# A change to a kernel

A Trainium2 kernel in raw Bass. Each change is traced through the code before it is run; then its result is given, and at the end why.

## The inputs

From the reference program:

~~~python
kernel_name = 'mk_gnn_resnorm_d4_gnn_r32_7d5563'
~~~

The reference program's inputs, by name, type and shape:

~~~text
x: float32 [128, 512]
src: int32 [4096]
dst: int32 [4096]
edge_attr_64: float32 [4096, 64]
L0_gnn_Wq: float32 [512, 512]
L0_gnn_bq: float32 [512]
L0_gnn_Wk: float32 [512, 512]
L0_gnn_bk: float32 [512]
L0_gnn_Wv: float32 [512, 512]
L0_gnn_bv: float32 [512]
L0_gnn_Wo: float32 [512, 512]
L0_gnn_bo: float32 [512]
L0_gnn_W1: float32 [512, 1024]
L0_gnn_b1: float32 [1024]
L0_gnn_W2: float32 [1024, 512]
L0_gnn_b2: float32 [512]
L0_gnn_g1: float32 [512]
L0_gnn_be1: float32 [512]
L0_gnn_g2: float32 [512]
L0_gnn_be2: float32 [512]
L1_gnn_W1: float32 [1088, 512]
L1_gnn_b1: float32 [512]
L1_gnn_W2: float32 [512, 512]
L1_gnn_b2: float32 [512]
L1_gnn_W3: float32 [1024, 512]
L1_gnn_b3: float32 [512]
L1_gnn_W4: float32 [512, 512]
L1_gnn_b4: float32 [512]
L1_gnn_gamma: float32 [512]
L1_gnn_beta: float32 [512]
L2_gnn_W1: float32 [512, 128]
L2_gnn_b1: float32 [128]
L2_gnn_W2: float32 [128, 512]
L2_gnn_b2: float32 [512]
L3_gnn_W_self: float32 [512, 512]
L3_gnn_W_neigh: float32 [512, 512]
L3_gnn_bias: float32 [512]
L3_gnn_gamma: float32 [512]
L3_gnn_beta: float32 [512]
~~~

## The kernel

This version passes the check below. Parts that the changes do not touch are left out, as marked.

~~~python
import concourse.bass as bass
from concourse import mybir
from contextlib import ExitStack
F32 = mybir.dt.float32
F32R = mybir.dt.float32r
BF16 = mybir.dt.bfloat16
I32 = mybir.dt.int32
ALU = mybir.AluOpType
ACT = mybir.ActivationFunctionType
AX = mybir.AxisListType
P = 128
N = 128
D = 512
KC = D // P
E = 4096
ET = E // P
EDIM = 64
HEADS = 8
HEAD = D // HEADS
FF = 2 * D
FC = FF // P
HID2 = 128
EPS = 1e-5
GT = 4
GE = GT * P
G = E // GE
LAG2 = 2
LAG3 = 4
HALF = KC * GE
TINY = 2.0 ** -63
ROWS = ["L0_gnn_bv", "L0_gnn_bo", "L0_gnn_g1", "L0_gnn_be1", "L0_gnn_b2", "L0_gnn_g2", "L0_gnn_be2",
        "L1_gnn_b2", "L1_gnn_b4", "L1_gnn_gamma", "L1_gnn_beta", "L2_gnn_b2",
        "L3_gnn_bias", "L3_gnn_gamma", "L3_gnn_beta"]
COLS = [("L0_gnn_bq", KC), ("L0_gnn_bk", KC), ("L0_gnn_b1", FC), ("L1_gnn_b1", KC), ("L1_gnn_b3", KC)]
def gnn_kernel(nc, a, out):
    ctx = ExitStack()
    with ctx:
        def sb(name, shape, dt=F32):
            return ctx.enter_context(nc.sbuf_tensor(name, shape, dt))
        def sem(name):
            return ctx.enter_context(nc.semaphore(name))
        Z = sb("Z", [P, 2, 2 * HALF])
        T = sb("T", [P, 2 * HALF])
        Dg = sb("Dg", [P, GT, N], F32R)
# ... lines 45 to 50 left out
        xs = sb("xs", [P, D])
        xT = sb("xT", [P, KC, N])
        xw = sb("xw", [P, D])
        y = sb("y", [P, D])
        iota_row = sb("iota_row", [P, P])
        iota_col = sb("iota_col", [P, 1])
        ident = sb("ident", [P, P])
        dcol = sb("dcol", [P, ET], I32)
# ... lines 59 to 68 left out
        tiny = sb("tiny", [P, 1])
        small_n = sb("small_n", [P, 2, N])
        Z0, Z1 = Z[:, 0, :], Z[:, 1, :]
        def chunks(v, k):
            return v.rearrange("p (c n) -> p c n", c=k)
        def stage(*tensors):
            with ExitStack() as st:
                made = []
                for name, words, dt in tensors:
                    t = st.enter_context(nc.sbuf_tensor(name, [P, words], dt))
                    made.append(t[:, :])
            return [t for t, (name, _, _) in zip(made, tensors) if not name.startswith("pad")]
        W = KC * D
# ... lines 82 to 84 left out
        Hhi, Hlo, Mhi, Mlo, W2hi, W2lo, Ahi, Alo, Bhi, Blo, ST, DT, EAT = stage(
            ("Hhi", 2 * W, F32R),
            ("Hlo", 2 * W, F32R),
            ("Mhi", W, F32R), ("Mlo", W, F32R),
            ("W2hi", W, F32R), ("W2lo", W, F32R),
            ("Ahi", D, F32R), ("Alo", D, F32R), ("Bhi", D, F32R), ("Blo", D, F32R),
            ("ST", E, F32R), ("DT", E, F32R),
            ("EAT", E, F32R))
        WsT, WnT, tail, WsR, WnR, W4, G1, G2, W3 = stage(
            ("WsT", W, F32), ("WnT", W, F32), ("tail", 2 * W, F32), ("pad1", 5 * W, F32),
            ("WsR", W, F32), ("WnR", W, F32), ("W4", W, F32), ("G1", D, F32), ("G2", D, F32),
            ("pad2", 2 * D, F32), ("W3", 2 * W, F32))
        stage_bytes = ctx.enter_context(nc.sbuf_tensor("stages", [P, 15 * W], F32))
        Wq, Wk, Wv, Wo, W4, WsR, WnR, WsT, WnT, G1 = (chunks(w, KC) for w in (Wq, Wk, Wv, Wo, W4, WsR, WnR, WsT, WnT, G1))
        W2hi, W2lo = chunks(W2hi, KC), chunks(W2lo, KC)
        W3 = chunks(W3, 2 * KC)
        Hhi, Hlo = (h.rearrange("p (a k n) -> p a k n", a=2, k=KC) for h in (Hhi, Hlo))
        Mhi, Mlo = chunks(Mhi, GT), chunks(Mlo, GT)
# ... lines 103 to 115 left out
        ffT = chunks(MB[:, 2 * D:4 * D], FC)
        xb = MA[:, D:2 * D]
        xb_late = tail[:, 7 * D:8 * D]
        Wc_raw = y
        idrow = [idrow0[0:1, :], T[0:1, :].bitcast(I32)]
        rowvec8 = chunks(rowvec8[0:1, :], 8)
        rowvec = sb("rowvec", [1, 2, D])
        ux = tail[:, 0:D]
        zu = tail[:, D:2 * D]
        tu = tail[:, 2 * D:3 * D]
        uT = chunks(tail[:, 3 * D:4 * D], KC)
        aggT = chunks(tail[:, 4 * D:5 * D], KC)
        agg_sb = tail[:, 5 * D:6 * D]
        r1g = tail[:, 6 * D + HID2:6 * D + 2 * HID2]
        p1g = tail[:, 6 * D + 2 * HID2:6 * D + 3 * HID2]
        nmT = chunks(tail[:, 7 * D:8 * D], KC)
        bank = [ctx.enter_context(nc.psum_tensor(f"bank{i}", [P, D], F32)) for i in range(8)]
        AGG, ST1, ST2 = bank[0], [bank[1], bank[2], bank[7]], bank[3:7]
        def quarter(b, j):
            return b[:, P * j:P * (j + 1)]
        col = {}
        at = 0
# ... lines 138 to 143 left out
        S = {}
        for name in ("x_in ids_in vecs_in ea_in wq_in wk_in wv_in wo_in f1_in f2_in w1ab_in wc_in w2_in w3_in w4_in g_in ws_in wn_in b1g_in "
                     "out_stored consts ident_ready x_transposed xT_ready cols_done cols_ready q_done k_done v_done "
                     "qk_ready v_ready onehot_bf ct_done ct_read scores_done scores_read s_centred exp_done attn_ready ao_done ao_ready wo_done "
                     "stat_ready rstd_ready nx_ready nT_done nT_ready f1_done ff_ready f2_done "
                     "ids_row bc_ready st_ready ea_hi ea_split ea_T ea_Tready w2_hi w2_split c_split ab_done ab_ready "
                     "graphT_ready graphT_done graph_ready deg_ready dinv_ready "
                     "z1_done z1_read z2_done z2_read sig1 sig2 log1 log2 tanh1 tanh2 h_mul h_hi h_lo m_mul m_hi m_lo m_lo_last m_oh agg_done st1_all "
                     "ux_done ux_ready agg_ready aggT_done aggT_ready u_done zu_ready u_act u_ready o_done "
                     "g0_done g0_ready g1_done g1_ready g2_done g2_ready g3_done nm_done nm_ready l3_done wt_done wt_ready y_final "
                     "dve_chain act_chain pool_chain").split():
            S[name] = sem(name)
        row_in = [sem(f"row_in{i}") for i in range(10)]
        row_out = sem("row_out")
        block = ctx.enter_context(nc.Block())
        def w_view(w):
            return w.rearrange("(c p) n -> p c n", p=P)
        def hop(eng, name):
            n = [0]
            def link(ins):
                n[0] += 1
                ins.then_inc(S[name], 1)
                eng.wait_ge(S[name], n[0])
            return link
        def z1(g):
            return chunks(Z[:, g % 2, 0:HALF], KC)
        def z2(g):
            return chunks(Z[:, g % 2, HALF:], GT)
        def units(g, j=0):
            return KC * g + j + (KC if g else 0)
        T1, T2 = chunks(T[:, 0:HALF], KC), chunks(T[:, HALF:], GT)
        @block.sync
        def _(sp):
            sp.dma_start(xs[:, :], a["x"]).then_inc(S["x_in"], 16)
            sp.dma_start(dcol[:, :], a["dst"].rearrange("(p t) -> p t", p=P)).then_inc(S["ids_in"], 16)
            sp.dma_start(Wq, w_view(a["L0_gnn_Wq"])).then_inc(S["wq_in"], 16)
            sp.wait_ge(S["vecs_in"], 16 * len(COLS))
            sp.dma_start(Wk, w_view(a["L0_gnn_Wk"])).then_inc(S["wk_in"], 16)
            sp.dma_start(ea_raw, a["edge_attr_64"].rearrange("(p t) n -> p t n", p=P)).then_inc(S["ea_in"], 16)
            sp.dma_start(Wv, w_view(a["L0_gnn_Wv"])).then_inc(S["wv_in"], 16)
            sp.dma_start(Wo, w_view(a["L0_gnn_Wo"])).then_inc(S["wo_in"], 16)
            sp.wait_ge(S["bc_ready"], 2)
            sp.dma_start(F1, w_view(a["L0_gnn_W1"])).then_inc(S["f1_in"], 16)
            sp.wait_ge(S["st_ready"], 2)
            sp.dma_start(W1ab, w_view(a["L1_gnn_W1"][0:2 * D, :])).then_inc(S["w1ab_in"], 16)
            sp.wait_ge(S["ea_split"], 1)
            sp.dma_start(W2raw, w_view(a["L1_gnn_W2"])).then_inc(S["w2_in"], 16)
            sp.wait_ge(S["ea_T"], 8)
            sp.dma_start(F2, w_view(a["L0_gnn_W2"])).then_inc(S["f2_in"], 16)
            for i in range(8, 15):
                if i >= 10:
                    sp.wait_ge(row_out, i - 1)
                sp.dma_start(rowvec[0:1, i % 2, :], a[ROWS[i]].rearrange("(o n) -> o n", o=1)).then_inc(row_in[8 + i % 2], 16)
            sp.wait_ge(S["z1_done"], units(G))
            sp.dma_start(W3, w_view(a["L1_gnn_W3"])).then_inc(S["w3_in"], 16)
            sp.dma_start(W4, w_view(a["L1_gnn_W4"])).then_inc(S["w4_in"], 16)
            sp.dma_start(G1, w_view(a["L2_gnn_W1"])).then_inc(S["g_in"], 16)
            sp.dma_start(G2, a["L2_gnn_W2"]).then_inc(S["g_in"], 16)
            sp.dma_start(WsR, w_view(a["L3_gnn_W_self"])).then_inc(S["ws_in"], 16)
            sp.dma_start(WnR, w_view(a["L3_gnn_W_neigh"])).then_inc(S["wn_in"], 16)
            sp.wait_ge(S["y_final"], 1)
            sp.dma_start(out, y[:, :]).then_inc(S["out_stored"], 16)
            sp.wait_ge(S["out_stored"], 16)
        @block.gpsimd
        def _(pool):
            chain = hop(pool, "pool_chain")
            pool.iota(iota_row[:, :], pattern=[[1, P]], base=0, channel_multiplier=0,
                      allow_small_or_imprecise_dtypes=True).then_inc(S["consts"], 1)
            pool.iota(iota_col[:, :], pattern=[[0, 1]], base=0, channel_multiplier=1,
                      allow_small_or_imprecise_dtypes=True).then_inc(S["consts"], 1)
            pool.memset(mhalf[:, :], -0.5).then_inc(S["consts"], 1)
            pool.wait_ge(S["consts"], 3)
            def row(i):
                if i < 8:
                    pool.wait_ge(row_in[i], 16)
                    src = rowvec8[:, i, :]
                else:
                    pool.wait_ge(row_in[8 + i % 2], 16 * (i // 2 - 3))
                    src = rowvec[0:1, i % 2, :]
                pool.partition_broadcast(rows[:, slot[ROWS[i]], :], src).then_inc(row_out, 1)
            def inverse_root(k, src, dst, ready, signal):
                pool.wait_ge(ready, k)
                pool.tensor_tensor(dst, src, mhalf[:, :], ALU.pow).then_inc(signal, 1)
            norms = [0]
            def norm():
                norms[0] += 1
                inverse_root(norms[0], mv[:, 1:2], rstd[:, :], S["stat_ready"], S["rstd_ready"])
            pool.wait_ge(S["ids_row"], 32)
            pool.partition_broadcast(src_bc, idrow[0]).then_inc(S["bc_ready"], 1)
            pool.partition_broadcast(dst_bc, idrow[1]).then_inc(S["bc_ready"], 1)
            row(0)
            pool.wait_ge(S["ea_hi"], 1)
            pool.tensor_tensor(EAs[:, :, EDIM:], ea_raw, EAs[:, :, 0:EDIM], ALU.subtract).then_inc(S["ea_split"], 1)
            for i in range(1, 8):
                row(i)
            inverse_root(1, small[:, 1:2], small[:, 2:3], S["deg_ready"], S["dinv_ready"])
            norm()
            pool.wait_ge(S["w2_hi"], 1)
            pool.tensor_tensor(W2lo[:, :, :], W2raw, W2hi.bitcast(F32), ALU.subtract).then_inc(S["w2_split"], 1)
            norm()
            norm()
            pool.wait_ge(S["nx_ready"], 3)
            for i in range(8, 15):
                row(i)
            def low(dst, z, high, signal):
                pool.tensor_tensor(dst, z, high.bitcast(F32), ALU.subtract).then_inc(signal, 1)
            for s in range(G + LAG2):
                if 1 <= s < G:
                    for h in range(2):
                        pool.wait_ge(S["h_hi"], 2 * s + h + 1)
                        e = slice(GE // 2 * h, GE // 2 * (h + 1))
                        low(Hlo[:, s % 2, :, e], z1(s)[:, :, e], Hhi[:, s % 2, :, e], S["h_lo"])
                if s >= LAG2:
                    g = s - LAG2
                    for h in range(1 if g == G - 1 else 2):
                        pool.wait_ge(S["m_hi"], 2 * g + h + 1)
                        t = slice(GT // 2 * h, GT // 2 * (h + 1))
                        low(Mlo[:, t, :], z2(g)[:, t, :], Mhi[:, t, :], S["m_lo"])
            for _ in range(5):
                norm()
        @block.scalar
        def _(act):
            act.dma_start(scol[:, :], a["src"].rearrange("(p t) -> p t", p=P)).then_inc(S["ids_in"], 16)
            act.dma_start(idrow[1], a["dst"].rearrange("(o n) -> o n", o=1)).then_inc(S["ids_row"], 16)
            act.dma_start(idrow[0], a["src"].rearrange("(o n) -> o n", o=1)).then_inc(S["ids_row"], 16)
            for name, k in COLS:
# ... lines 270 to 275 left out
            def bias_out(dst, src, name, j, func=ACT.Identity):
                return act.activation(dst, src, func, bias=cols[:, col[name] + j:col[name] + j + 1])
# ... lines 278 to 300 left out
            act.wait_ge(S["w2_in"], 16)
            act.activation(W2hi[:, :, :], W2raw, ACT.Copy).then_inc(S["w2_hi"], 1)
            def mish(g1, g2):
                t2 = T1 if g2 == G - 1 else T2
                if g1 is not None:
                    act.wait_ge(S["z1_read"], units(g1 + 1))
                    if g1 >= 1:
                        act.wait_ge(S["h_mul"], 2 * g1)
                    act.activation(T1, z1(g1), ACT.Sigmoid, scale=-1.0).then_inc(S["sig1"], 1)
                if g2 is not None:
                    for h in range(2):
                        act.wait_ge(S["z2_read"], GT * g2 + 2 * (h + 1))
                        if g2 == G - 1:
                            act.wait_ge(S["h_mul"], 2 * G)
                        elif g2 >= 1:
                            act.wait_ge(S["m_mul"], 2 * g2)
                        t = slice(2 * h, 2 * (h + 1))
                        act.activation(t2[:, t, :], z2(g2)[:, t, :], ACT.Sigmoid, scale=-1.0).then_inc(S["sig2"], 1)
                if g1 is not None:
                    act.wait_ge(S["sig1"], g1 + 2)
                    act.activation(T1, T1, ACT.Ln, bias=tiny[:, 0:1]).then_inc(S["log1"], 1)
                if g2 is not None:
                    act.wait_ge(S["sig2"], 2 * (g2 + 1))
                    act.activation(t2, t2, ACT.Ln, bias=tiny[:, 0:1]).then_inc(S["log2"], 1)
                act.preload_act_table_set("sigmoid_and_others")
                if g1 is not None:
                    act.wait_ge(S["log1"], g1 + 2)
                    for h in range(2):
                        e = slice(GE // 2 * h, GE // 2 * (h + 1))
                        act.activation(T1[:, :, e], T1[:, :, e], ACT.Tanh, scale=-1.0).then_inc(S["tanh1"], 1)
                if g2 is not None:
                    act.wait_ge(S["log2"], g2 + 1)
                    for h in range(2):
                        t = slice(2 * h, 2 * (h + 1))
                        act.activation(t2[:, t, :], t2[:, t, :], ACT.Tanh, scale=-1.0).then_inc(S["tanh2"], 1)
            for h in range(2):
                e = slice(GE // 2 * h, GE // 2 * (h + 1))
                act.wait_ge(S["z1_read"], KC * (h + 1))
                act.activation(T1[:, :, e], z1(0)[:, :, e], ACT.Sigmoid, scale=-1.0).then_inc(S["sig1"], 1)
                act.wait_ge(S["sig1"], h + 1)
                act.activation(T1[:, :, e], T1[:, :, e], ACT.Ln, bias=tiny[:, 0:1]).then_inc(S["log1"], 1)
                act.preload_act_table_set("sigmoid_and_others")
                act.wait_ge(S["log1"], h + 1)
                act.activation(T1[:, :, e], T1[:, :, e], ACT.Tanh, scale=-1.0).then_inc(S["tanh1"], 1)
            for g in range(1, G - 1):
                mish(g, g - LAG2 if g >= LAG2 else None)
            mish(G - 1, None)
            for g in range(G - 1 - LAG2, G):
                mish(None, g)
            act.wait_ge(S["zu_ready"], 1)
            act.activation(tu, zu, ACT.Sigmoid, scale=-1.0).then_inc(S["act_chain"], 1)
            act.wait_ge(S["act_chain"], 1)
            act.activation(tu, tu, ACT.Ln, bias=tiny[:, 0:1]).then_inc(S["act_chain"], 1)
            act.wait_ge(S["act_chain"], 2)
            act.activation(tu, tu, ACT.Tanh, scale=-1.0).then_inc(S["u_act"], 1)
        @block.tensor
        def _(pe):
            mm = nc.tensor.matmul
            def transpose4(dst, src, signal):
                for c in range(KC):
                    last = nc.tensor.transpose(quarter(dst, c), src[:, P * c:P * (c + 1)], ident[:, :])
                last.then_inc(signal, 1)
            def nodes_by(dst, lhs, rhs, signal, parts=KC):
                for c in range(parts):
                    last = mm(dst[:, :], lhs[:, c, :], rhs[:, c, :], start=c == 0, stop=c == parts - 1)
                last.then_inc(signal, 1)
            def features_by(dst, j0, js, w, rhs, parts, signal, c0=0):
                for j in js:
                    for c in range(parts):
                        last = mm(quarter(dst, j - j0), w[:, c0 + c, P * j:P * (j + 1)], rhs[:, c, :], start=c == 0, stop=c == parts - 1)
                last.then_inc(signal, 1)
            pe.wait_ge(S["ident_ready"], 1)
            pe.wait_ge(S["x_in"], 16)
            transpose4(bank[1], xs, S["x_transposed"])
            pe.wait_ge(S["vecs_in"], 16 * len(COLS))
            nc.tensor.transpose(bank[7][:, 0:24], vecs[:, :], ident[0:24, 0:24]).then_inc(S["cols_done"], 1)
            pe.wait_ge(S["xT_ready"], 1)
            pe.wait_ge(S["wq_in"], 16)
# ... lines 379 to 393 left out
            def edge_transposes(lo, hi):
                for q in range(lo, hi):
                    if q >= 2:
                        pe.wait_ge(S["ea_Tready"], q - 1)
                    for k in range(4):
                        last = nc.tensor.transpose(quarter(bank[5 + q % 2], k), EAs[:, 4 * q + k, :], ident[:, :])
                    last.then_inc(S["ea_T"], 1)
# ... lines 401 to 432 left out
            pe.wait_ge(S["ab_ready"], 2)
            pe.wait_ge(S["c_split"], 1)
            pe.wait_ge(S["w2_split"], 1)
            def first_layer(g):
                halves = 2 if g == 0 else 1
                width = GE // halves
                for i in range(halves * KC):
                    half, j = i // KC, i % KC
                    edges = slice(GE * g + width * half, GE * g + width * (half + 1))
                    u = units(g) + i
                    if u >= 3:
                        pe.wait_ge(S["z1_read"], u - 2)
                    f = slice(P * j, P * (j + 1))
                    terms = [(Chi, EAT), (Clo, EAT), (Ahi, ST), (Alo, ST), (Bhi, DT), (Blo, DT)]
                    for k, (w, x) in enumerate(terms):
                        if u == 0 and w is Bhi:
                            pe.wait_ge(S["ab_ready"], 4)
                        last = mm(ST1[u % 3][:, 0:width], w[:, f], x[:, edges], start=k == 0, stop=k == len(terms) - 1)
                    last.then_inc(S["z1_done"], 1)
            def second_layer(g, h):
                pe.wait_ge(S["h_lo"], 2 * g + h + 1)
                hh, hl = Hhi[:, g % 2], Hlo[:, g % 2]
                for t in (2 * h, 2 * h + 1):
                    if g >= 1:
                        pe.wait_ge(S["z2_read"], GT * (g - 1) + t + 1)
                    e = slice(P * t, P * (t + 1))
                    for c in range(KC):
                        for i, (x, w) in enumerate([(hh, W2hi), (hh, W2lo), (hl, W2hi)]):
                            last = mm(ST2[t][:, :], x[:, c, e], w[:, c, :], start=c == 0 and i == 0, stop=c == KC - 1 and i == 2)
                    last.then_inc(S["z2_done"], 1)
            def sum_messages(g):
                pe.wait_ge(S["m_oh"], g + 1)
                for t in range(GT):
                    pe.wait_ge(S["m_lo"], 2 * g + (1 if t < GT // 2 or g == G - 1 else 2))
                    if g == G - 1 and t == GT // 2:
                        pe.wait_ge(S["m_lo_last"], 1)
                    mm(AGG[:, :], Dg[:, t, :], Mhi[:, t, :], start=g == 0 and t == 0, stop=False)
                    last = mm(AGG[:, :], Dg[:, t, :], Mlo[:, t, :], start=False, stop=g == G - 1 and t == GT - 1)
                last.then_inc(S["agg_done"], 1)
            def turn(q):
                w = WsR if q < KC else WnR
                if q >= 2:
                    pe.wait_ge(S["wt_ready"], q - 1)
                for k in range(KC):
                    last = nc.tensor.transpose(quarter(bank[3 + q % 2], k), w[:, k, P * (q % KC):P * (q % KC + 1)], ident[:, :])
                last.then_inc(S["wt_done"], 1)
            for s in range(G + LAG2):
                if s < G:
                    first_layer(s)
                if s >= LAG2:
                    second_layer(s - LAG2, 0)
                    if LAG3 <= s <= G:
                        sum_messages(s - LAG3)
                    second_layer(s - LAG2, 1)
            sum_messages(G - 3)
            pe.wait_ge(S["w3_in"], 16)
            pe.wait_ge(S["z1_read"], units(G))
            features_by(bank[7], 0, range(KC), W3, xT, KC, S["ux_done"])
            sum_messages(G - 2)
            pe.wait_ge(S["ws_in"], 16)
            pe.wait_ge(S["wn_in"], 16)
            pe.wait_ge(S["z2_read"], GT * G)
            for q in range(2 * KC):
                turn(q)
            sum_messages(G - 1)
            pe.wait_ge(S["agg_ready"], 1)
            transpose4(bank[1], agg_sb, S["aggT_done"])
            pe.wait_ge(S["aggT_ready"], 1)
            features_by(bank[2], 0, range(KC), W3, aggT, KC, S["u_done"], c0=KC)
            pe.wait_ge(S["u_ready"], 1)
            pe.wait_ge(S["w4_in"], 16)
            nodes_by(bank[5], uT, W4, S["o_done"])
            pe.wait_ge(S["nx_ready"], 5)
            for j in range(KC):
                last = mm(quarter(bank[1], j), xs[:, P * j:P * (j + 1)], Ahat[:, :], start=True, stop=True)
            last.then_inc(S["g0_done"], 1)
            pe.wait_ge(S["g0_ready"], 1)
            pe.wait_ge(S["g_in"], 32)
            for c in range(KC):
                last = mm(bank[3][:, 0:HID2], xT[:, c, :], G1[:, c, :], start=c == 0, stop=c == KC - 1)
            last.then_inc(S["g1_done"], 1)
            pe.wait_ge(S["g1_ready"], 1)
            mm(bank[4][:, 0:N], r1g, Ahat[:, :], start=True, stop=True).then_inc(S["g2_done"], 1)
            pe.wait_ge(S["g2_ready"], 1)
            mm(bank[5][:, :], p1g, G2, start=True, stop=True).then_inc(S["g3_done"], 1)
# ... lines 518 to 530 left out
        def _(dve):
# ... lines 532 to 534 left out
            def norm(src, dst):
                norms[0] += 1
                chain(v.bn_stats(stats[:, :], src))
                chain(v.bn_aggr(mv[:, :], stats[:, :]))
                v.tensor_scalar(mv[:, 1:2], mv[:, 1:2], EPS, None, ALU.add).then_inc(S["stat_ready"], 1)
                dve.wait_ge(S["rstd_ready"], norms[0])
                return v.tensor_scalar(dst, src, mv[:, 0:1], rstd[:, 0:1], ALU.subtract, ALU.mult)
            def norm_gain(src, dst, gain, plus):
                norms[0] += 1
                chain(v.bn_stats(stats[:, :], src))
                chain(v.bn_aggr(mv[:, :], stats[:, :]))
                v.tensor_scalar(mv[:, 1:2], mv[:, 1:2], EPS, None, ALU.add).then_inc(S["stat_ready"], 1)
                chain(v.scalar_tensor_tensor(out=src, in0=src, scalar=mv[:, 0:1], in1=gain, op0=ALU.subtract, op1=ALU.mult))
                dve.wait_ge(S["rstd_ready"], norms[0])
                return v.scalar_tensor_tensor(out=dst, in0=src, scalar=rstd[:, 0:1], in1=plus, op0=ALU.mult, op1=ALU.add)
            def r(name):
                return rows[:, slot[name], :]
# ... lines 552 to 560 left out
            def node_hot(one, ids):
                v.tensor_scalar(one[:, :].rearrange("n (t p) -> n t p", p=P), ids.rearrange("n (p t) -> n t p", p=P),
                                iota_col[:, 0:1], None, ALU.is_equal).then_inc(S["st_ready"], 1)
# ... lines 564 to 627 left out
            def z1_out(g, j):
                dve.wait_ge(S["z1_done"], units(g, j) + 1)
                if j == 0 and g >= 2:
                    dve.wait_ge(S["h_lo"], 2 * (g - 1))
                c = col["L1_gnn_b1"] + j
                v.tensor_scalar(z1(g)[:, j, :], ST1[units(g, j) % 3][:, :], cols[:, c:c + 1], None, ALU.add).then_inc(S["z1_read"], 1)
            def z1_out_half(h, j):
                u = KC * h + j
                dve.wait_ge(S["z1_done"], u + 1)
                c = col["L1_gnn_b1"] + j
                v.tensor_scalar(z1(0)[:, j, GE // 2 * h:GE // 2 * (h + 1)], ST1[u % 3][:, 0:GE // 2], cols[:, c:c + 1], None,
                                ALU.add).then_inc(S["z1_read"], 1)
            def z2_out(g, t):
                dve.wait_ge(S["z2_done"], GT * g + t + 1)
                if t == 0 and g >= 2:
                    dve.wait_ge(S["m_lo"], 2 * (g - 1))
                v.tensor_tensor(z2(g)[:, t, :], ST2[t][:, :], r("L1_gnn_b2"), ALU.add).then_inc(S["z2_read"], 1)
            def h_product(g, h):
                e = slice(GE // 2 * h, GE // 2 * (h + 1))
                dve.wait_ge(S["tanh1"], 2 * g + h + 1)
                v.tensor_tensor(z1(g)[:, :, e], z1(g)[:, :, e], T1[:, :, e], ALU.mult).then_inc(S["h_mul"], 1)
            def h_high(g, h):
                e = slice(GE // 2 * h, GE // 2 * (h + 1))
                dve.wait_ge(S["h_mul"], 2 * g + h + 1)
                if g >= 2:
                    dve.wait_ge(S["z2_done"], GT * (g - 1))
                v.tensor_copy(Hhi[:, g % 2, :, e], z1(g)[:, :, e]).then_inc(S["h_hi"], 1)
                if g == 0:
                    dve.wait_ge(S["h_hi"], h + 1)
                    v.tensor_tensor(Hlo[:, 0, :, e], z1(0)[:, :, e], Hhi[:, 0, :, e].bitcast(F32), ALU.subtract).then_inc(S["h_lo"], 1)
            def m_product(g, h):
                t = slice(2 * h, 2 * (h + 1))
                dve.wait_ge(S["tanh2"], 2 * g + h + 1)
                v.tensor_tensor(z2(g)[:, t, :], z2(g)[:, t, :], (T1 if g == G - 1 else T2)[:, t, :], ALU.mult).then_inc(S["m_mul"], 1)
            def one_hot(g):
                if g >= 1:
                    dve.wait_ge(S["agg_done"], g)
                v.tensor_tensor(Dg[:, :, :], dcol[:, GT * g:GT * (g + 1)].unsqueeze(2).to_broadcast([P, GT, N]),
                                iota_row[:, :].unsqueeze(1).to_broadcast([P, GT, N]), ALU.is_equal).then_inc(S["m_oh"], 1)
            def m_high(g, h):
                t = slice(2 * h, 2 * (h + 1))
                dve.wait_ge(S["m_mul"], 2 * g + h + 1)
                v.tensor_copy(Mhi[:, t, :], z2(g)[:, t, :]).then_inc(S["m_hi"], 1)
                if g == G - 1 and h == 1:
                    dve.wait_ge(S["m_hi"], 2 * g + h + 1)
                    v.tensor_tensor(Mlo[:, t, :], z2(g)[:, t, :], Mhi[:, t, :].bitcast(F32), ALU.subtract).then_inc(S["m_lo_last"], 1)
            for s in range(G + LAG2 + 1):
                gh, g2, gm = s - 1, s - LAG2, s - 1 - LAG2
                if s == 0:
                    for i in range(2 * KC):
                        z1_out_half(i // KC, i % KC)
                elif s < G:
                    for j in range(KC):
                        z1_out(s, j)
                late = s >= G
                if 0 <= gh < G:
                    h_product(gh, 0)
                    h_high(gh, 0)
                if 0 <= g2 < G:
                    z2_out(g2, 0)
                if 0 <= gh < G:
                    h_product(gh, 1)
                    h_high(gh, 1)
                if 0 <= g2 < G:
                    z2_out(g2, 1)
                    if late:
                        z2_out(g2, 2)
                        z2_out(g2, 3)
                if gm >= 0:
                    if gm == G - 1:
                        for q in range(2 * KC):
                            dve.wait_ge(S["wt_done"], q + 1)
                            if q == 0:
                                dve.wait_ge(S["z2_done"], GT * G)
                            v.tensor_copy((WsT if q < KC else WnT)[:, q % KC, :], bank[3 + q % 2][:, :]).then_inc(S["wt_ready"], 1)
                        one_hot(gm)
                    m_product(gm, 0)
                if 0 <= g2 < G and not late:
                    z2_out(g2, 2)
                if gm == G - 1:
                    m_high(gm, 0)
                if gm >= 0:
                    m_product(gm, 1)
                if 0 <= g2 < G and not late:
                    z2_out(g2, 3)
                if gm >= 0:
                    if gm < G - 1:
                        one_hot(gm)
                        m_high(gm, 0)
                    m_high(gm, 1)
            dve.wait_ge(S["ux_done"], 1)
            c = col["L1_gnn_b3"]
            v.tensor_tensor(chunks(ux, KC), bank[7][:, :].rearrange("p (j n) -> p j n", j=KC),
                            cols[:, c:c + KC].unsqueeze(2).to_broadcast([P, KC, N]), ALU.add).then_inc(S["ux_ready"], 1)
            dve.wait_ge(row_out, 15)
            chain(v.tensor_tensor(xw[:, :], xs[:, :], r("L1_gnn_b4"), ALU.add))
            chain(v.tensor_tensor(xb_late, xs[:, :], r("L1_gnn_beta"), ALU.add))
            dve.wait_ge(S["agg_done"], G)
            v.tensor_copy(agg_sb, AGG[:, :]).then_inc(S["agg_ready"], 1)
            dve.wait_ge(S["aggT_done"], 1)
            v.tensor_copy(aggT.rearrange("p c n -> p (c n)"), bank[1][:, :]).then_inc(S["aggT_ready"], 1)
            dve.wait_ge(S["u_done"], 1)
            dve.wait_ge(S["ux_ready"], 1)
            v.tensor_tensor(zu, bank[2][:, :], ux, ALU.add).then_inc(S["zu_ready"], 1)
            dve.wait_ge(S["u_act"], 1)
            v.tensor_tensor(uT.rearrange("p c n -> p (c n)"), zu, tu, ALU.mult).then_inc(S["u_ready"], 1)
            dve.wait_ge(S["o_done"], 1)
            chain(v.tensor_tensor(y[:, :], bank[5][:, :], xw[:, :], ALU.add))
            chain(norm_gain(y[:, :], y[:, :], r("L1_gnn_gamma"), xb_late))
            norm(y[:, :], xs[:, :]).then_inc(S["nx_ready"], 2)
            dve.wait_ge(S["g0_done"], 1)
            v.tensor_copy(xT[:, :, :].rearrange("p c n -> p (c n)"), bank[1][:, :]).then_inc(S["g0_ready"], 1)
# ... lines 740 to 760 left out
def kernel(**inputs):
# ... lines 762 to 767 left out
    for name, value in inputs.items():
        v = np.ascontiguousarray(value)
        arrays[f"in_{name}"] = v
        args[name] = nc.dram_tensor(f"in_{name}", v.shape, mb.dt.from_np(v.dtype), kind="ExternalInput").ap()
    out = nc.dram_tensor("out_0", (N, D), F32, kind="ExternalOutput").ap()
# ... lines 773 to 776 left out
~~~

## The check

Each version is built for the chip and then run in the instruction-level simulator with its race detector on. The run must end, and the outputs must be finite and agree with the reference within bounds. A version can fail by a data race, a semaphore race, a deadlock, NaN or inf, wrong values, a read of memory that it has not written, or a refusal by the build. The simulator fills memory that was never written with NaN and refuses most reads of bytes that still belong to an earlier tile.

## Change 1, to the kernel above

~~~diff
--- before.py
+++ after.py
@@ -28,6 +28,7 @@
 LAG3 = 4
 HALF = KC * GE
 TINY = 2.0 ** -63
+TOP = 2.0 ** 16
 ROWS = ["L0_gnn_bv", "L0_gnn_bo", "L0_gnn_g1", "L0_gnn_be1", "L0_gnn_b2", "L0_gnn_g2", "L0_gnn_be2",
         "L1_gnn_b2", "L1_gnn_b4", "L1_gnn_gamma", "L1_gnn_beta", "L2_gnn_b2",
         "L3_gnn_bias", "L3_gnn_gamma", "L3_gnn_beta"]
@@ -116,6 +117,8 @@
         ffT = chunks(MB[:, 2 * D:4 * D], FC)
         xb = MA[:, D:2 * D]
         xb_late = tail[:, 7 * D:8 * D]
+        Dg6, Dg7 = chunks(y[:, :], GT), chunks(xw[:, :], GT)
+        den = [tail[:, 2 * D:3 * D], tail[:, 3 * D:4 * D]]
         Wc_raw = y
         idrow = [idrow0[0:1, :], T[0:1, :].bitcast(I32)]
         rowvec8 = chunks(rowvec8[0:1, :], 8)
@@ -131,6 +134,7 @@
         nmT = chunks(tail[:, 7 * D:8 * D], KC)
         bank = [ctx.enter_context(nc.psum_tensor(f"bank{i}", [P, D], F32)) for i in range(8)]
         AGG, ST1, ST2 = bank[0], [bank[1], bank[2], bank[7]], bank[3:7]
+        TURN = (bank[3], bank[4], bank[6], bank[0])
         def quarter(b, j):
             return b[:, P * j:P * (j + 1)]
         col = {}
@@ -148,7 +152,7 @@
                      "stat_ready rstd_ready nx_ready nT_done nT_ready f1_done ff_ready f2_done "
                      "ids_row bc_ready st_ready ea_hi ea_split ea_T ea_Tready w2_hi w2_split c_split ab_done ab_ready "
                      "graphT_ready graphT_done graph_ready deg_ready dinv_ready "
-                     "z1_done z1_read z2_done z2_read sig1 sig2 log1 log2 tanh1 tanh2 h_mul h_hi h_lo m_mul m_hi m_lo m_lo_last m_oh agg_done st1_all "
+                     "z1_done z1_read z2_done z2_read sig1 sig2 log1 log2 tanh1 tanh2 h_mul h_hi h_lo m_mul m_hi m_lo m_oh oh_late e_exp e_top e_q e_den e_inv e_zq e_zq_last m_exp agg_done st1_all "
                      "ux_done ux_ready agg_ready aggT_done aggT_ready u_done zu_ready u_act u_ready o_done "
                      "g0_done g0_ready g1_done g1_ready g2_done g2_ready g3_done nm_done nm_ready l3_done wt_done wt_ready y_final "
                      "dve_chain act_chain pool_chain").split():
@@ -255,10 +259,15 @@
                         low(Hlo[:, s % 2, :, e], z1(s)[:, :, e], Hhi[:, s % 2, :, e], S["h_lo"])
                 if s >= LAG2:
                     g = s - LAG2
-                    for h in range(1 if g == G - 1 else 2):
+                    if g >= G - 2:
+                        continue
+                    for h in range(2):
                         pool.wait_ge(S["m_hi"], 2 * g + h + 1)
                         t = slice(GT // 2 * h, GT // 2 * (h + 1))
                         low(Mlo[:, t, :], z2(g)[:, t, :], Mhi[:, t, :], S["m_lo"])
+            for t in range(GT - 1):
+                pool.wait_ge(S["e_q"], t + 1)
+                pool.tensor_tensor(z2(G - 1)[:, t, :], z2(G - 1)[:, t, :], T2[:, t, :], ALU.mult).then_inc(S["e_zq"], 1)
             for _ in range(5):
                 norm()
         @block.scalar
@@ -301,7 +310,6 @@
             act.wait_ge(S["w2_in"], 16)
             act.activation(W2hi[:, :, :], W2raw, ACT.Copy).then_inc(S["w2_hi"], 1)
             def mish(g1, g2):
-                t2 = T1 if g2 == G - 1 else T2
                 if g1 is not None:
                     act.wait_ge(S["z1_read"], units(g1 + 1))
                     if g1 >= 1:
@@ -310,18 +318,16 @@
                 if g2 is not None:
                     for h in range(2):
                         act.wait_ge(S["z2_read"], GT * g2 + 2 * (h + 1))
-                        if g2 == G - 1:
-                            act.wait_ge(S["h_mul"], 2 * G)
-                        elif g2 >= 1:
+                        if g2 >= 1:
                             act.wait_ge(S["m_mul"], 2 * g2)
                         t = slice(2 * h, 2 * (h + 1))
-                        act.activation(t2[:, t, :], z2(g2)[:, t, :], ACT.Sigmoid, scale=-1.0).then_inc(S["sig2"], 1)
+                        act.activation(T2[:, t, :], z2(g2)[:, t, :], ACT.Sigmoid, scale=-1.0).then_inc(S["sig2"], 1)
                 if g1 is not None:
                     act.wait_ge(S["sig1"], g1 + 2)
                     act.activation(T1, T1, ACT.Ln, bias=tiny[:, 0:1]).then_inc(S["log1"], 1)
                 if g2 is not None:
                     act.wait_ge(S["sig2"], 2 * (g2 + 1))
-                    act.activation(t2, t2, ACT.Ln, bias=tiny[:, 0:1]).then_inc(S["log2"], 1)
+                    act.activation(T2, T2, ACT.Ln, bias=tiny[:, 0:1]).then_inc(S["log2"], 1)
                 act.preload_act_table_set("sigmoid_and_others")
                 if g1 is not None:
                     act.wait_ge(S["log1"], g1 + 2)
@@ -332,7 +338,7 @@
                     act.wait_ge(S["log2"], g2 + 1)
                     for h in range(2):
                         t = slice(2 * h, 2 * (h + 1))
-                        act.activation(t2[:, t, :], t2[:, t, :], ACT.Tanh, scale=-1.0).then_inc(S["tanh2"], 1)
+                        act.activation(T2[:, t, :], T2[:, t, :], ACT.Tanh, scale=-1.0).then_inc(S["tanh2"], 1)
             for h in range(2):
                 e = slice(GE // 2 * h, GE // 2 * (h + 1))
                 act.wait_ge(S["z1_read"], KC * (h + 1))
@@ -345,14 +351,33 @@
             for g in range(1, G - 1):
                 mish(g, g - LAG2 if g >= LAG2 else None)
             mish(G - 1, None)
-            for g in range(G - 1 - LAG2, G):
-                mish(None, g)
+            mish(None, G - 3)
+            for h in range(2):
+                act.wait_ge(S["z2_read"], GT * (G - 2) + 2 * (h + 1))
+                act.wait_ge(S["h_mul"], 2 * G)
+                t = slice(2 * h, 2 * (h + 1))
+                act.activation(T1[:, t, :], z2(G - 2)[:, t, :], ACT.Sigmoid, scale=-1.0).then_inc(S["sig2"], 1)
+            act.wait_ge(S["sig2"], 2 * (G - 1))
+            act.activation(T1, T1, ACT.Ln, bias=tiny[:, 0:1]).then_inc(S["log2"], 1)
+            act.preload_act_table_set("exp_and_others")
+            def last_exp(t):
+                act.wait_ge(S["z2_read"], GT * (G - 1) + t + 1)
+                act.wait_ge(S["m_mul"], 2 * (G - 2))
+                act.activation(T2[:, t, :], z2(G - 1)[:, t, :], ACT.Exp).then_inc(S["e_exp"], 1)
+            last_exp(0)
+            act.wait_ge(S["log2"], G - 1)
+            for h in range(2):
+                t = slice(2 * h, 2 * (h + 1))
+                act.activation(T1[:, t, :], T1[:, t, :], ACT.Tanh, scale=-1.0).then_inc(S["tanh2"], 1)
+                last_exp(h + 1)
+            last_exp(3)
             act.wait_ge(S["zu_ready"], 1)
-            act.activation(tu, zu, ACT.Sigmoid, scale=-1.0).then_inc(S["act_chain"], 1)
-            act.wait_ge(S["act_chain"], 1)
-            act.activation(tu, tu, ACT.Ln, bias=tiny[:, 0:1]).then_inc(S["act_chain"], 1)
-            act.wait_ge(S["act_chain"], 2)
-            act.activation(tu, tu, ACT.Tanh, scale=-1.0).then_inc(S["u_act"], 1)
+            act.activation(tu, zu, ACT.Exp).then_inc(S["u_act"], 1)
+            for q in range(2 * KC):
+                if q == 0:
+                    act.wait_ge(S["z2_done"], GT * G)
+                act.wait_ge(S["wt_done"], q + 1)
+                act.activation((WsT if q < KC else WnT)[:, q % KC, :], TURN[q % 4][:, :], ACT.Copy).then_inc(S["wt_ready"], 1)
         @block.tensor
         def _(pe):
             mm = nc.tensor.matmul
@@ -369,6 +394,10 @@
                     for c in range(parts):
                         last = mm(quarter(dst, j - j0), w[:, c0 + c, P * j:P * (j + 1)], rhs[:, c, :], start=c == 0, stop=c == parts - 1)
                 last.then_inc(signal, 1)
+            def keep_warm(n, b):
+                idle = ident[:, :].bitcast(BF16)
+                for _ in range(n):
+                    mm(b[:, :], idle[:, 0:P], idle.unsqueeze(1).to_broadcast([P, 2, 2 * P]), start=True, stop=True)
             pe.wait_ge(S["ident_ready"], 1)
             pe.wait_ge(S["x_in"], 16)
             transpose4(bank[1], xs, S["x_transposed"])
@@ -433,10 +462,10 @@
             pe.wait_ge(S["ab_ready"], 2)
             pe.wait_ge(S["c_split"], 1)
             pe.wait_ge(S["w2_split"], 1)
-            def first_layer(g):
+            def first_layer(g, lo=0, hi=None):
                 halves = 2 if g == 0 else 1
                 width = GE // halves
-                for i in range(halves * KC):
+                for i in range(lo, halves * KC if hi is None else hi):
                     half, j = i // KC, i % KC
                     edges = slice(GE * g + width * half, GE * g + width * (half + 1))
                     u = units(g) + i
@@ -463,51 +492,70 @@
             def sum_messages(g):
                 pe.wait_ge(S["m_oh"], g + 1)
                 for t in range(GT):
-                    pe.wait_ge(S["m_lo"], 2 * g + (1 if t < GT // 2 or g == G - 1 else 2))
-                    if g == G - 1 and t == GT // 2:
-                        pe.wait_ge(S["m_lo_last"], 1)
+                    pe.wait_ge(S["m_lo"], 2 * g + (1 if t < GT // 2 else 2))
                     mm(AGG[:, :], Dg[:, t, :], Mhi[:, t, :], start=g == 0 and t == 0, stop=False)
-                    last = mm(AGG[:, :], Dg[:, t, :], Mlo[:, t, :], start=False, stop=g == G - 1 and t == GT - 1)
+                    last = mm(AGG[:, :], Dg[:, t, :], Mlo[:, t, :], start=False, stop=False)
                 last.then_inc(S["agg_done"], 1)
+            def sum_late(g, t):
+                return mm(AGG[:, :], (Dg6 if g == G - 2 else Dg7)[:, t, :], z2(g)[:, t, :], start=False, stop=g == G - 1 and t == GT - 1)
             def turn(q):
                 w = WsR if q < KC else WnR
-                if q >= 2:
-                    pe.wait_ge(S["wt_ready"], q - 1)
+                if q >= 4:
+                    pe.wait_ge(S["wt_ready"], q - 3)
                 for k in range(KC):
-                    last = nc.tensor.transpose(quarter(bank[3 + q % 2], k), w[:, k, P * (q % KC):P * (q % KC + 1)], ident[:, :])
+                    last = nc.tensor.transpose(quarter(TURN[q % 4], k), w[:, k, P * (q % KC):P * (q % KC + 1)], ident[:, :])
                 last.then_inc(S["wt_done"], 1)
-            for s in range(G + LAG2):
+            first_layer(0)
+            first_layer(1)
+            first_layer(2, 0, 1)
+            second_layer(0, 0)
+            first_layer(2, 1, 2)
+            second_layer(0, 1)
+            first_layer(2, 2, KC)
+            for s in range(LAG2 + 1, G + LAG2):
                 if s < G:
                     first_layer(s)
-                if s >= LAG2:
-                    second_layer(s - LAG2, 0)
-                    if LAG3 <= s <= G:
-                        sum_messages(s - LAG3)
-                    second_layer(s - LAG2, 1)
+                second_layer(s - LAG2, 0)
+                if LAG3 <= s <= G:
+                    sum_messages(s - LAG3)
+                second_layer(s - LAG2, 1)
             sum_messages(G - 3)
             pe.wait_ge(S["w3_in"], 16)
             pe.wait_ge(S["z1_read"], units(G))
-            features_by(bank[7], 0, range(KC), W3, xT, KC, S["ux_done"])
-            sum_messages(G - 2)
-            pe.wait_ge(S["ws_in"], 16)
-            pe.wait_ge(S["wn_in"], 16)
-            pe.wait_ge(S["z2_read"], GT * G)
-            for q in range(2 * KC):
-                turn(q)
-            sum_messages(G - 1)
+            features_by(bank[7], 0, (0, 1), W3, xT, KC, S["ux_done"])
+            pe.wait_ge(S["oh_late"], 2)
+            for t in range(GT):
+                pe.wait_ge(S["m_mul"], 2 * (G - 2) + (1 if t < GT // 2 else 2))
+                sum_late(G - 2, t)
+            for t in range(GT):
+                pe.wait_ge(S["m_exp"], t + 1)
+                last = sum_late(G - 1, t)
+            last.then_inc(S["agg_done"], 1)
+            features_by(bank[7], 0, (2,), W3, xT, KC, S["ux_done"])
             pe.wait_ge(S["agg_ready"], 1)
             transpose4(bank[1], agg_sb, S["aggT_done"])
+            features_by(bank[7], 0, (3,), W3, xT, KC, S["ux_done"])
             pe.wait_ge(S["aggT_ready"], 1)
             features_by(bank[2], 0, range(KC), W3, aggT, KC, S["u_done"], c0=KC)
+            pe.wait_ge(S["ws_in"], 16)
+            pe.wait_ge(S["z2_read"], GT * G)
+            for q in range(KC):
+                turn(q)
+            keep_warm(12, bank[7])
             pe.wait_ge(S["u_ready"], 1)
             pe.wait_ge(S["w4_in"], 16)
             nodes_by(bank[5], uT, W4, S["o_done"])
+            pe.wait_ge(S["wn_in"], 16)
+            for q in range(KC, 2 * KC):
+                turn(q)
+            keep_warm(12, bank[7])
             pe.wait_ge(S["nx_ready"], 5)
             for j in range(KC):
                 last = mm(quarter(bank[1], j), xs[:, P * j:P * (j + 1)], Ahat[:, :], start=True, stop=True)
             last.then_inc(S["g0_done"], 1)
             pe.wait_ge(S["g0_ready"], 1)
             pe.wait_ge(S["g_in"], 32)
+            pe.wait_ge(S["wt_ready"], 2 * KC)
             for c in range(KC):
                 last = mm(bank[3][:, 0:HID2], xT[:, c, :], G1[:, c, :], start=c == 0, stop=c == KC - 1)
             last.then_inc(S["g1_done"], 1)
@@ -658,79 +706,124 @@
             def m_product(g, h):
                 t = slice(2 * h, 2 * (h + 1))
                 dve.wait_ge(S["tanh2"], 2 * g + h + 1)
-                v.tensor_tensor(z2(g)[:, t, :], z2(g)[:, t, :], (T1 if g == G - 1 else T2)[:, t, :], ALU.mult).then_inc(S["m_mul"], 1)
+                v.tensor_tensor(z2(g)[:, t, :], z2(g)[:, t, :], (T1 if g == G - 2 else T2)[:, t, :], ALU.mult).then_inc(S["m_mul"], 1)
             def one_hot(g):
-                if g >= 1:
+                if 1 <= g < G - 2:
                     dve.wait_ge(S["agg_done"], g)
-                v.tensor_tensor(Dg[:, :, :], dcol[:, GT * g:GT * (g + 1)].unsqueeze(2).to_broadcast([P, GT, N]),
-                                iota_row[:, :].unsqueeze(1).to_broadcast([P, GT, N]), ALU.is_equal).then_inc(S["m_oh"], 1)
+                dst, signal = {G - 2: (Dg6, S["oh_late"]), G - 1: (Dg7, S["oh_late"])}.get(g, (Dg[:, :, :], S["m_oh"]))
+                v.tensor_tensor(dst, dcol[:, GT * g:GT * (g + 1)].unsqueeze(2).to_broadcast([P, GT, N]),
+                                iota_row[:, :].unsqueeze(1).to_broadcast([P, GT, N]), ALU.is_equal).then_inc(signal, 1)
             def m_high(g, h):
                 t = slice(2 * h, 2 * (h + 1))
                 dve.wait_ge(S["m_mul"], 2 * g + h + 1)
                 v.tensor_copy(Mhi[:, t, :], z2(g)[:, t, :]).then_inc(S["m_hi"], 1)
-                if g == G - 1 and h == 1:
-                    dve.wait_ge(S["m_hi"], 2 * g + h + 1)
-                    v.tensor_tensor(Mlo[:, t, :], z2(g)[:, t, :], Mhi[:, t, :].bitcast(F32), ALU.subtract).then_inc(S["m_lo_last"], 1)
-            for s in range(G + LAG2 + 1):
+            def h_out(g, h):
+                h_product(g, h)
+                h_high(g, h)
+            for i in range(2 * KC):
+                z1_out_half(i // KC, i % KC)
+            for j in range(3):
+                z1_out(1, j)
+            h_out(0, 0)
+            z1_out(1, 3)
+            h_out(0, 1)
+            z1_out(2, 0)
+            z2_out(0, 0)
+            z2_out(0, 1)
+            z1_out(2, 1)
+            z2_out(0, 2)
+            z2_out(0, 3)
+            z1_out(2, 2)
+            h_out(1, 0)
+            z1_out(2, 3)
+            h_out(1, 1)
+            for s in range(LAG2 + 1, G):
                 gh, g2, gm = s - 1, s - LAG2, s - 1 - LAG2
-                if s == 0:
-                    for i in range(2 * KC):
-                        z1_out_half(i // KC, i % KC)
-                elif s < G:
-                    for j in range(KC):
-                        z1_out(s, j)
-                late = s >= G
-                if 0 <= gh < G:
-                    h_product(gh, 0)
-                    h_high(gh, 0)
-                if 0 <= g2 < G:
-                    z2_out(g2, 0)
-                if 0 <= gh < G:
-                    h_product(gh, 1)
-                    h_high(gh, 1)
-                if 0 <= g2 < G:
-                    z2_out(g2, 1)
-                    if late:
-                        z2_out(g2, 2)
-                        z2_out(g2, 3)
-                if gm >= 0:
-                    if gm == G - 1:
-                        for q in range(2 * KC):
-                            dve.wait_ge(S["wt_done"], q + 1)
-                            if q == 0:
-                                dve.wait_ge(S["z2_done"], GT * G)
-                            v.tensor_copy((WsT if q < KC else WnT)[:, q % KC, :], bank[3 + q % 2][:, :]).then_inc(S["wt_ready"], 1)
-                        one_hot(gm)
-                    m_product(gm, 0)
-                if 0 <= g2 < G and not late:
-                    z2_out(g2, 2)
-                if gm == G - 1:
-                    m_high(gm, 0)
-                if gm >= 0:
-                    m_product(gm, 1)
-                if 0 <= g2 < G and not late:
-                    z2_out(g2, 3)
-                if gm >= 0:
-                    if gm < G - 1:
-                        one_hot(gm)
-                        m_high(gm, 0)
-                    m_high(gm, 1)
-            dve.wait_ge(S["ux_done"], 1)
+                for j in range(KC):
+                    z1_out(s, j)
+                h_out(gh, 0)
+                z2_out(g2, 0)
+                h_out(gh, 1)
+                z2_out(g2, 1)
+                m_product(gm, 0)
+                z2_out(g2, 2)
+                m_product(gm, 1)
+                z2_out(g2, 3)
+                one_hot(gm)
+                m_high(gm, 0)
+                m_high(gm, 1)
+            h_out(G - 1, 0)
+            z2_out(G - 2, 0)
+            h_out(G - 1, 1)
+            for t in range(1, GT):
+                z2_out(G - 2, t)
+            m_product(G - 3, 0)
+            m_product(G - 3, 1)
+            one_hot(G - 3)
+            m_high(G - 3, 0)
+            m_high(G - 3, 1)
+            one_hot(G - 2)
+            one_hot(G - 1)
+            z2_out(G - 1, 0)
+            z2_out(G - 1, 1)
+            def last_tiles(*tiles):
+                for t in tiles:
+                    dve.wait_ge(S["e_exp"], t + 1)
+                    v.tensor_scalar(T2[:, t, :], T2[:, t, :], TOP, None, ALU.min).then_inc(S["e_top"], 1)
+                for t in tiles:
+                    dve.wait_ge(S["e_top"], t + 1)
+                    v.scalar_tensor_tensor(out=T2[:, t, :], in0=T2[:, t, :], scalar=2.0, in1=T2[:, t, :],
+                                           op0=ALU.add, op1=ALU.mult).then_inc(S["e_q"], 1)
+                for t in tiles:
+                    dve.wait_ge(S["e_q"], t + 1)
+                    if t >= 2:
+                        dve.wait_ge(S["m_exp"], t - 1)
+                    v.tensor_scalar(den[t % 2], T2[:, t, :], 2.0, None, ALU.add).then_inc(S["e_den"], 1)
+                    if t == GT - 1:
+                        v.tensor_tensor(z2(G - 1)[:, t, :], z2(G - 1)[:, t, :], T2[:, t, :], ALU.mult).then_inc(S["e_zq_last"], 1)
+                for t in tiles:
+                    dve.wait_ge(S["e_den"], t + 1)
+                    v.reciprocal(den[t % 2], den[t % 2]).then_inc(S["e_inv"], 1)
+            def last_quotients(*tiles):
+                for t in tiles:
+                    dve.wait_ge(S["e_inv"], t + 1)
+                    if t < GT - 1:
+                        dve.wait_ge(S["e_zq"], t + 1)
+                    else:
+                        dve.wait_ge(S["e_zq_last"], 1)
+                    v.tensor_tensor(z2(G - 1)[:, t, :], z2(G - 1)[:, t, :], den[t % 2], ALU.mult).then_inc(S["m_exp"], 1)
+            dve.wait_ge(S["z2_done"], GT * (G - 1))
+            last_tiles(0, 1)
+            z2_out(G - 1, 2)
+            m_product(G - 2, 0)
+            m_product(G - 2, 1)
+            last_quotients(0, 1)
+            z2_out(G - 1, 3)
+            last_tiles(2)
+            last_tiles(3)
+            last_quotients(2, 3)
+            dve.wait_ge(S["agg_done"], G - 1)
+            v.tensor_copy(agg_sb, AGG[:, :]).then_inc(S["agg_ready"], 1)
+            dve.wait_ge(row_out, 15)
+            chain(v.tensor_tensor(xw[:, :], xs[:, :], r("L1_gnn_b4"), ALU.add))
+            dve.wait_ge(S["aggT_done"], 1)
+            v.tensor_copy(aggT.rearrange("p c n -> p (c n)"), bank[1][:, :]).then_inc(S["aggT_ready"], 1)
+            dve.wait_ge(S["ux_done"], 3)
             c = col["L1_gnn_b3"]
             v.tensor_tensor(chunks(ux, KC), bank[7][:, :].rearrange("p (j n) -> p j n", j=KC),
                             cols[:, c:c + KC].unsqueeze(2).to_broadcast([P, KC, N]), ALU.add).then_inc(S["ux_ready"], 1)
-            dve.wait_ge(row_out, 15)
-            chain(v.tensor_tensor(xw[:, :], xs[:, :], r("L1_gnn_b4"), ALU.add))
             chain(v.tensor_tensor(xb_late, xs[:, :], r("L1_gnn_beta"), ALU.add))
-            dve.wait_ge(S["agg_done"], G)
-            v.tensor_copy(agg_sb, AGG[:, :]).then_inc(S["agg_ready"], 1)
-            dve.wait_ge(S["aggT_done"], 1)
-            v.tensor_copy(aggT.rearrange("p c n -> p (c n)"), bank[1][:, :]).then_inc(S["aggT_ready"], 1)
             dve.wait_ge(S["u_done"], 1)
             dve.wait_ge(S["ux_ready"], 1)
             v.tensor_tensor(zu, bank[2][:, :], ux, ALU.add).then_inc(S["zu_ready"], 1)
             dve.wait_ge(S["u_act"], 1)
-            v.tensor_tensor(uT.rearrange("p c n -> p (c n)"), zu, tu, ALU.mult).then_inc(S["u_ready"], 1)
+            uTf = uT.rearrange("p c n -> p (c n)")
+            chain(v.tensor_scalar(tu, tu, TOP, None, ALU.min))
+            chain(v.scalar_tensor_tensor(out=tu, in0=tu, scalar=2.0, in1=tu, op0=ALU.add, op1=ALU.mult))
+            v.tensor_tensor(uTf, zu, tu, ALU.mult)
+            chain(v.tensor_scalar(tu, tu, 2.0, None, ALU.add))
+            chain(v.reciprocal(tu, tu))
+            v.tensor_tensor(uTf, uTf, tu, ALU.mult).then_inc(S["u_ready"], 1)
             dve.wait_ge(S["o_done"], 1)
             chain(v.tensor_tensor(y[:, :], bank[5][:, :], xw[:, :], ALU.add))
             chain(norm_gain(y[:, :], y[:, :], r("L1_gnn_gamma"), xb_late))
~~~

### Trace

1. Hunks in order.
- Constants and aliases: `TOP`; `Dg6, Dg7` over `y`, `xw`; `den` over tail 2D..4D; `TURN` = banks 3, 4, 6, 0.
- Semaphores: `m_lo_last` goes; `oh_late`, `e_*`, `m_exp` come.
- Pool: low parts only for groups 0..5, then three products `z2(7)*T2`.
- Scalar: group 6 in T1, group 7 by Exp in T2, `tu` by Exp, eight `TURN` copies.
- Tensor: `keep_warm` on bank 7, split `first_layer`, `sum_late`, reordered tail, `turn` over four banks.
- Vector: `one_hot` targets, unrolled schedule, `last_tiles`, `last_quotients`, rational form of u.

2. Start of the pipeline, G = 8. Does the new interleave block? `units(2)` = 12.
- Tensor u=12 needs `z1_read` 10, given by eight halves and `z1_out(1,0..1)`. `second_layer(0,0)` needs `h_lo` 1, from `h_out(0,0)`, which follows `z1_out(1,2)`. u=13 needs 11 and u=15 needs 13, which is `z1_out(2,0)`.
- Vector waits in the order u=12, tiles 0 and 1, u=13, tiles 2 and 3, u=14. That matches the tensor issue order.
- `h_out(1,0)` needs `tanh1` 3. Scalar `mish(1,None)` needs `z1_read` 12 and `h_mul` 2, both earlier on Vector. No cycle.

3. Middle trip s=5. `z1_out(5)` waits `h_lo` 8. Group 2's product needs `tanh2` from `mish(4,2)`, whose waits are `z1_read` 24 and earlier, `h_mul` 8, `z2_read` 12 and `m_mul` 4, all issued before. PE at s=5 sums group 1, whose high parts come at Vector s=4. This advances.

4. Last groups, counts. `m_lo` reaches 12 (groups 0..5). `z2_out(7,0)` wants 2*6 = 12, so it is met. `m_high` for group 5 gives `m_hi` 12. `one_hot(5)` wants `agg_done` 5, given by `sum_messages(4)` at s=8. `sum_messages(5)` makes 6, and the last `sum_late` makes 7 = G-1, the number waited for by `agg_sb`. The counts agree.

5. Scalar tail. `sig2` is 12 from `mish` plus 2 = 14 = 2*(G-1). `log2` is 6+1 = 7 = G-1. Overwriting T1 needs `h_mul` 16. Overwriting T2 needs `m_mul` 12, so groups 0..5 are multiplied. `last_exp(1)` needs `z2_read` 30, and `z2_out(7,1)` comes before `last_tiles(0,1)`. `last_exp(2)` needs 31, from `z2_out(7,2)`, which precedes `m_product(6,·)`. `last_exp(3)` needs 32, from `z2_out(7,3)`, which precedes `last_tiles(2)`. No block.

6. Is `den` still owned by Hlo? W = 2048 = 4D words, so tail 0..4D is Hlo parity 0, last read by group 6. `dve.wait_ge(S["z2_done"], GT * (G - 1))` is 28, the end of group 6. Closed. Reuse of den by tiles 2 and 3 has `dve.wait_ge(S["m_exp"], t - 1)`, values 1 and 2.

7. Products in place. Pool's `z2(7)` write waits `e_q`, which follows `e_exp`, so Scalar's read of z2 is over. Vector's quotient waits `e_zq` for t<3 and `e_zq_last` for t=3. PE waits `m_exp` t+1. T2 is only read from `e_q` on. Ordered.

8. Operands of `sum_late`. `Dg6`/`Dg7` and `z2(g)` are all F32, 128 x 128 by 128 x 512, one bank. `oh_late` 2 covers both one-hots. Adding with start=False continues a group whose first matmul was in `sum_messages(0)`. `y` and `xw` are rewritten after `o_done` and after `agg_done` 7. Their earlier users are partly left out; `c_split` is awaited by PE before this phase. Exp overflow is cut by `ALU.min` with 65536, and the square near 2^32 is finite.

9. Vector's u form: `uTf` is written with no increment of its own and read three instructions later. Two chained instructions with waits stand between. The Trainium skill says Vector's queue is strict FIFO and that one intervening op or a semaphore removes the stale read. No failure is shown.

10. `TURN` banks. Banks 3, 4, 6 were ST2: `pe.wait_ge(S["z2_read"], GT * G)` is 32. Bank 0 at q=3 was AGG, read into `agg_sb`, and PE has passed `agg_ready`. For q≥4, `wt_ready` q-3 frees the bank. WsT and WnT overlay Hhi; Scalar has `z2_done` 32. G1 into bank 3 waits `wt_ready` 8. Scalar issues the copies only after `u_act`, but PE waits for none before `u_ready`, so there is no cycle.

11. Bank 7. Writers: `features_by(bank[7], ...)` in three parts, `ux_done` 1, 2, 3. Reader: Vector, `bank[7][:, :].rearrange(...)` after `ux_done` 3, which then increments `ux_ready`. The next writer is `keep_warm(12, bank[7])`, with `start=True` over all 512 columns. Does PE learn that the read is over?
- PE's waits before that call: `agg_ready`, `aggT_ready`, `ws_in`, `z2_read` 32. `turn(0..3)` adds none, because `if q >= 4` is false.
- Vector order: `agg_sb` copy, xw, aggT copy with `aggT_ready`, then `dve.wait_ge(S["ux_done"], 3)`, then the bank 7 read. The last Vector signal PE has seen, `aggT_ready`, comes before the read.
- `u_ready`, which would imply the read, is awaited only after `keep_warm`. `ux_ready` is awaited only by Vector.
- Could `ws_in` or `z2_read` imply it? `ws_in` comes from Sync after `z1_done`, and `z2_read` 32 comes from `z2_out(7,3)`, far earlier. Neither does.

12. Between the two stand 16 matmuls of `u_done` and 16 transposes on PE. That makes a late meeting likely in time, but time is no order. The Trainium skill on PSUM asks for a semaphore guard per bank and quadrant between a TensorE write and a VectorE read. Here a full-bank write and a full-bank read on all four quadrants have none. Before the change, nothing printed wrote bank 7 between the ux read and `u_ready`.

13. The second `keep_warm` follows `u_ready`, which Vector raises after the ux read, so it is ordered. Its operands are BF16 views of `ident`, 256 columns repeated twice = 512, stationary 128 columns; values are finite.

14. Weighing: counts, tail aliases and the start schedule close. The unordered pair on bank 7, PE's first `keep_warm` against Vector's ux read, exists in the dependency graph on every schedule. The forecast is a report of a data race there; values would probably be right if timing alone decided.

Verdict before the run: it fails with a data race (chance of passing: 6 in 100).

### Result

The version produced NaN or inf.

~~~text
NonfiniteError: dt.float32@tail_set+512:[[4096, 128], [1, 512]]_acted has 67 nonfinite elements, 0.10223388671875%
~~~

## Trying a fix

The message names the activation result for the operand at `tail` offset 512. D is 512, so that operand is `zu`, read by `act.activation(tu, zu, ACT.Exp)`; 67 of 128 x 512 results are 0.102 percent. Float32 Exp overflows just above 88.7, and `zu` holds sums over many messages. The change replaced Sigmoid, Ln and Tanh, which stay finite there. Step 8 relied on `ALU.min` with `TOP`, but that comes after Exp, when the infinity is already written. The argument must be capped first, keeping `zu` itself for the product. `last_exp` makes the same slip on `z2(G - 1)`, though its values passed here. Separately, step 11's missing order on bank 7 stands: the first `keep_warm` needs `ux_ready`.

~~~diff
--- before.py
+++ after.py
@@ -30,4 +30,5 @@
 TINY = 2.0 ** -63
 TOP = 2.0 ** 16
+CAP = 16.0
 ROWS = ["L0_gnn_bv", "L0_gnn_bo", "L0_gnn_g1", "L0_gnn_be1", "L0_gnn_b2", "L0_gnn_g2", "L0_gnn_be2",
         "L1_gnn_b2", "L1_gnn_b4", "L1_gnn_gamma", "L1_gnn_beta", "L2_gnn_b2",
@@ -153,5 +154,5 @@
                      "ids_row bc_ready st_ready ea_hi ea_split ea_T ea_Tready w2_hi w2_split c_split ab_done ab_ready "
                      "graphT_ready graphT_done graph_ready deg_ready dinv_ready "
-                     "z1_done z1_read z2_done z2_read sig1 sig2 log1 log2 tanh1 tanh2 h_mul h_hi h_lo m_mul m_hi m_lo m_oh oh_late e_exp e_top e_q e_den e_inv e_zq e_zq_last m_exp agg_done st1_all "
+                     "z1_done z1_read z2_done z2_read sig1 sig2 log1 log2 tanh1 tanh2 h_mul h_hi h_lo m_mul m_hi m_lo m_oh oh_late e_cap e_exp e_top e_q e_den e_inv e_zq e_zq_last m_exp agg_done st1_all "
                      "ux_done ux_ready agg_ready aggT_done aggT_ready u_done zu_ready u_act u_ready o_done "
                      "g0_done g0_ready g1_done g1_ready g2_done g2_ready g3_done nm_done nm_ready l3_done wt_done wt_ready y_final "
@@ -362,7 +363,6 @@
             act.preload_act_table_set("exp_and_others")
             def last_exp(t):
-                act.wait_ge(S["z2_read"], GT * (G - 1) + t + 1)
-                act.wait_ge(S["m_mul"], 2 * (G - 2))
-                act.activation(T2[:, t, :], z2(G - 1)[:, t, :], ACT.Exp).then_inc(S["e_exp"], 1)
+                act.wait_ge(S["e_cap"], t + 1)
+                act.activation(T2[:, t, :], T2[:, t, :], ACT.Exp).then_inc(S["e_exp"], 1)
             last_exp(0)
             act.wait_ge(S["log2"], G - 1)
@@ -372,6 +372,6 @@
                 last_exp(h + 1)
             last_exp(3)
-            act.wait_ge(S["zu_ready"], 1)
-            act.activation(tu, zu, ACT.Exp).then_inc(S["u_act"], 1)
+            act.wait_ge(S["e_cap"], GT + 1)
+            act.activation(tu, tu, ACT.Exp).then_inc(S["u_act"], 1)
             for q in range(2 * KC):
                 if q == 0:
@@ -542,4 +542,5 @@
             for q in range(KC):
                 turn(q)
+            pe.wait_ge(S["ux_ready"], 1)
             keep_warm(12, bank[7])
             pe.wait_ge(S["u_ready"], 1)
@@ -691,4 +692,7 @@
                     dve.wait_ge(S["m_lo"], 2 * (g - 1))
                 v.tensor_tensor(z2(g)[:, t, :], ST2[t][:, :], r("L1_gnn_b2"), ALU.add).then_inc(S["z2_read"], 1)
+                if g == G - 1:
+                    dve.wait_ge(S["z2_read"], GT * g + t + 1)
+                    v.tensor_scalar(T2[:, t, :], z2(g)[:, t, :], CAP, None, ALU.min).then_inc(S["e_cap"], 1)
             def h_product(g, h):
                 e = slice(GE // 2 * h, GE // 2 * (h + 1))
@@ -817,4 +821,6 @@
             dve.wait_ge(S["ux_ready"], 1)
             v.tensor_tensor(zu, bank[2][:, :], ux, ALU.add).then_inc(S["zu_ready"], 1)
+            dve.wait_ge(S["zu_ready"], 1)
+            v.tensor_scalar(tu, zu, CAP, None, ALU.min).then_inc(S["e_cap"], 1)
             dve.wait_ge(S["u_act"], 1)
             uTf = uT.rearrange("p c n -> p (c n)")
~~~

Exp of at most 16 is about 8.9e6, finite and above `TOP`, so the later quotient is unchanged. `e_cap` reaches 4 for the tiles and 5 for `tu`. T2 is free because Vector has waited for `m_mul` 12, and `tu` because `agg_done` 7 follows `m_exp` 4. Vector reaches `ux_ready` before it needs the next PE result. The remaining risk is a later fault that the early stop hid, such as the unsignalled first write of `uTf` or an unprinted use of a bank. Chance of passing: 77 in 100.

The patched version passed the check.

The pass confirms that capping the argument before Exp removes the overflow. It does not prove the bank 7 wait or the `last_exp` caps, which no run tested alone, and the patched version was not run on a chip. The patch cures the fault and keeps the change. The caps leave the quotients as they were and only keep inf out of the values on the way, which the check demands; the wait on `ux_ready` adds an order that the printed code lacked. It gives up PE's freedom to start the first `keep_warm` before Vector's ux read, and adds a Vector pass per capped operand. With the cap of 16 in place, both `TOP` cuts after Exp should no longer be needed, since the square of 8.9e6 is about 7.9e13 and finite in float32.

## Why change 1 failed

The deciding rule is the check's own: NaN or inf is a failure in itself, and it was applied here to a value on the way, not only to the output. A limit therefore has to stand before the instruction that can overflow. Before the change, Sigmoid, Ln with `tiny` and Tanh protected these lines, since their intermediates stay bounded or grow only linearly.

On a chip (not run), inf or a large saturated value would probably be cut to 65536 by the old `min`, giving the same quotient. Probably only the checker objects to the overflow.

Bank 7 has a rule of its own. The Trainium skill's page on PSUM asks for a semaphore guard by bank and quadrant between a TensorE write and a VectorE read.

The trace in hindsight. Step 8 went wrong: "Exp overflow is cut by `ALU.min` with 65536". It looked at the value after the cut and assumed that only that value counts. The printed check lists NaN or inf as a failure of its own. The Exp of `zu` precedes its cut by a whole semaphore handshake, and no printed line bounded `zu`. Step 9 took up the form of u without asking for the range of its input. Whether the limit stood before or after Exp was visible before the run.

The race of steps 11 and 12 holds on the printed code. The first run neither confirms nor refutes it; likely that run stopped first. The patched version has the wait, so its pass does not show what the detector would have said without it. Step 14 ranked the race first without weighing the overflow. The counts of steps 4, 5 and 10 recount correctly.

To carry over. When a bounded activation chain is replaced by a bare Exp, check that the input is limited before the Exp. A `min` on its result comes too late for a check that rejects inf in intermediates.
